# A change to a kernel

A Trainium2 kernel in raw Bass. Each change is traced through the code before it is run; then its result is given, and at the end why.

## The inputs

From the reference program:

~~~python
kernel_name = 'mk_adaln_d1_jaxref_r4_58890e'
_drawn_inputs = setup_inputs
def setup_inputs(seed: int=0):
    np.random.seed(seed)
    _w = jnp.asarray
    def _L0_attn_setup():
        import jax, jax.numpy as jnp
        import numpy as np
        B, T, EMB, HEADS = (4, 512, 256, 16)
        CHUNK = EMB // HEADS
        key = jax.random.key(seed)
        kx, kq, kk, kv, ku = jax.random.split(key, 5)
        s = CHUNK ** (-0.5)
        return {'x': jax.random.normal(kx, (B, T, EMB), jnp.float32), 'Wq': jax.random.normal(kq, (CHUNK, CHUNK), jnp.float32) * s, 'Wk': jax.random.normal(kk, (CHUNK, CHUNK), jnp.float32) * s, 'Wv': jax.random.normal(kv, (CHUNK, CHUNK), jnp.float32) * s, 'Wu': jax.random.normal(ku, (EMB, EMB), jnp.float32) * EMB ** (-0.5), 'bu': jnp.zeros((EMB,), jnp.float32)}
    _L0_attn_in = _L0_attn_setup()
    def _L0_ffn_setup():
        import jax, jax.numpy as jnp
        import numpy as np
        E = 16
        K = 4
        NG = 4
        TG = 2
        SCALE = 2.5
        NORM_TOPK = True
        H = 256
        I = 128
        SH_I = I * 2
        B, S = (2, 512)
        key = jax.random.key(seed)
        ks = jax.random.split(key, 9)
        def w(k, shape, fan_in):
            return jax.random.normal(k, shape, jnp.float32) * (1.0 / np.sqrt(fan_in))
        return {'hidden_states': jax.random.normal(ks[0], (B, S, H), jnp.float32), 'gate_w': w(ks[1], (E, H), H), 'gate_bias': jnp.zeros((E,), jnp.float32), 'Wg': w(ks[2], (E, I, H), H), 'Wu': w(ks[3], (E, I, H), H), 'Wd': w(ks[4], (E, H, I), I), 'Ws_g': w(ks[5], (SH_I, H), H), 'Ws_u': w(ks[6], (SH_I, H), H), 'Ws_d': w(ks[7], (H, SH_I), SH_I)}
    _L0_ffn_in = _L0_ffn_setup()
    _L0_c = _w((lambda *s: np.random.randn(*s).astype(np.float32) * 0.05)(1, 256))
    _L0_wmod = _w((lambda *s: np.random.randn(*s).astype(np.float32) * 0.05)(256, 6 * 256) * 256 ** (-0.5))
    _d = {'L0_attn_x': _L0_attn_in['x'], 'L0_attn_Wq': _L0_attn_in['Wq'], 'L0_attn_Wk': _L0_attn_in['Wk'], 'L0_attn_Wv': _L0_attn_in['Wv'], 'L0_attn_Wu': _L0_attn_in['Wu'], 'L0_attn_bu': _L0_attn_in['bu'], 'L0_ffn_gate_w': _L0_ffn_in['gate_w'], 'L0_ffn_gate_bias': _L0_ffn_in['gate_bias'], 'L0_ffn_Wg': _L0_ffn_in['Wg'], 'L0_ffn_Wu': _L0_ffn_in['Wu'], 'L0_ffn_Wd': _L0_ffn_in['Wd'], 'L0_ffn_Ws_g': _L0_ffn_in['Ws_g'], 'L0_ffn_Ws_u': _L0_ffn_in['Ws_u'], 'L0_ffn_Ws_d': _L0_ffn_in['Ws_d'], 'L0_c': _L0_c, 'L0_wmod': _L0_wmod}
    _x0 = _d['L0_attn_x']
    _d['L0_attn_x'] = jax.random.normal(jax.random.fold_in(jax.random.key(seed), 1), (1, 4096, 256), dtype=_x0.dtype)
    del _x0
    return _d
def setup_inputs(seed=0):
    import zlib
    import numpy as np
    out = dict(_drawn_inputs(seed))
    spreads = {'L0_attn_bu': (0.0, 0.1), 'L0_ffn_gate_bias': (0.0, 0.1)}
    factors = {}
    for name, (base, spread) in spreads.items():
        noise = np.random.default_rng([zlib.crc32(name.encode()), seed]).standard_normal(out[name].shape)
        drawn = base * np.exp(spread * noise) if base else spread * noise
        out[name] = jnp.asarray(drawn.astype(out[name].dtype))
    for name, factor in factors.items():
        out[name] = (out[name] * factor).astype(out[name].dtype)
    return out
~~~

## The kernel

This version passes the check below. Parts that the changes do not touch are left out, as marked.

~~~python
import itertools
from contextlib import ExitStack
import concourse.bass as bass
from concourse import mybir
F32 = mybir.dt.float32
F32R = mybir.dt.float32r
BF16 = mybir.dt.bfloat16
I32 = mybir.dt.int32
ALU = mybir.AluOpType
ACT = mybir.ActivationFunctionType
AX_X = mybir.AxisListType.X
P = 128
T = 4096
D = 256
H = 16
C = D // H
NS = D // P
NT = T // P
BW = 512
NB = T // BW
TPB = BW // P
# ... lines 22 to 25 left out
HG = H // NG4
# ... lines 27 to 32 left out
NG = 4
TG = 2
RSCALE = 2.5
I = 128
U = E + 2
WU = 2 * NS * I + D
EPG = E // NG
XW = D + E + NG
NTILES = (T * TG + NG * (BW - 1)) // BW
# ... lines 42 to 49 left out
        for part in range(3):
            load_k_part(eng, t, d, G, ab, part, c0, c1, which)
def load_k_part(eng, t, d, G, ab, part, c0, c1, which):
    rows = d["ks"][part % 2, HG * C * G:HG * C * (G + 1), c0:c1]
    r0 = RG * ab + C * part
    eng.dma_start(t["K"][G % 2][r0:r0 + C, :, c0:c1].bitcast(F32),
                  rows.rearrange("(p g c) n -> g c p n", g=2, c=C)[ab]).then_inc(which, 16)
def load_q(eng, t, d, n):
    G, j = BLOCKS[n]
    for ab in range(2):
        for part in range(3):
            rows = d["qs"][part // 2, HG * C * G:HG * C * (G + 1), j * BW:(j + 1) * BW]
            r0 = RG * ab + C * part
            eng.dma_start(t["Q"][r0:r0 + C, n % QR, :, :].bitcast(F32),
                          rows.rearrange("(p g c) n -> g c p n", g=2, c=C)[ab]).then_inc(t["s_q"][n % QR], 16)
def stored(eng, t, c):
    eng.wait_ge(t["s_store"][c % 4], 16 * (c // 4 + 1))
def prepare(nc, t, d):
    with ExitStack() as ctx:
        def sb(name, shape, dt):
            return ctx.enter_context(nc.sbuf_tensor(name, shape, dt))
        def sem(name):
            return ctx.enter_context(nc.semaphore(name))
# ... lines 73 to 90 left out
        half = sb("half", [P, NT], F32)
# ... lines 92 to 96 left out
        tp = [ctx.enter_context(nc.psum_tensor(f"tp{i}", [P, BW], F32)) for i in range(2)]
# ... lines 98 to 109 left out
        s_tp, s_hT, s_wbd = sem("transposed"), sem("hT_ready"), sem("wbd_ready")
# ... lines 111 to 114 left out
        with nc.Block() as block:
# ... lines 116 to 142 left out
            def _(pool):
# ... lines 144 to 157 left out
                pool.memset(half[:, :], -0.5).then_inc(s_const, 1)
                pool.wait_ge(s_const, 1)
                def power(g):
                    pool.wait_ge(s_ve, g + 1)
                    c0, c1 = g * GT, (g + 1) * GT
                    pool.tensor_tensor(rstd[:, c0:c1], ve[:, c0:c1], half[:, c0:c1], ALU.pow).then_inc(s_rstd, 1)
# ... lines 164 to 182 left out
            def _(dve):
# ... lines 184 to 197 left out
                def modulation():
                    dve.wait_ge(s_modp, 1)
                    link(dve.tensor_copy(t["mod"][:, 0:4], modp[:, 0:4]))
                    dve.tensor_scalar(t["mod"][:, 2:4], t["mod"][:, 2:4], 1.0, None, ALU.add).then_inc(s_mod, 1)
# ... lines 202 to 219 left out
                def statistics(g):
# ... lines 221 to 228 left out
                    dve.tensor_scalar(ve[:, ts[0]:ts[-1] + 1], mv[:, ts[0]:ts[-1] + 1, 1], EPS, None,
                                      ALU.add).then_inc(s_ve, 1)
                def normalised(b):
                    dve.wait_ge(s_rstd, b // 2 + 1)
                    if b >= 2:
                        dve.wait_ge(s_tp, NS * (b - 1))
# ... lines 235 to 263 left out
            def _(act):
# ... lines 265 to 272 left out
                def modulated(b):
                    for s in range(NS):
                        act.wait_ge(s_tp, NS * b + s + 1)
# ... lines 276 to 286 left out
                for c, (b, s, w) in enumerate(chunks):
# ... lines 288 to 292 left out
                    act.activation(hl[:, c % PR, 0, :], qk[c % QKR][:, :], ACT.Copy).then_inc(s_hi, 1)
# ... lines 294 to 296 left out
            def _(pe):
# ... lines 298 to 306 left out
                def turn(b):
                    pe.wait_ge(s_xn, TPB * (b + 1))
                    for s in range(NS):
# ... lines 310 to 314 left out
                        ins.then_inc(s_tp, 1)
# ... lines 316 to 360 left out
S_RING = 2
# ... lines 362 to 384 left out
def attention_order():
    jobs = []
# ... lines 387 to 399 left out
    ring, sent, asked, weighed = [0], [0], [0], [0]
# ... lines 401 to 407 left out
    def scores(now, most=len(jobs)):
        until = sent[0] + most
        while sent[0] < min(until, len(jobs)) and target(now) >= sent[0] + 1 - 1e-6:
            x, first, last = jobs[sent[0]]
# ... lines 412 to 421 left out
    def closing(now):
        before = len(events)
# ... lines 424 to 490 left out
def attend(nc, t, d):
    with ExitStack() as ctx:
        def sb(name, shape, dt):
            return ctx.enter_context(nc.sbuf_tensor(name, shape, dt))
        def sem(name):
            return ctx.enter_context(nc.semaphore("at_" + name))
# ... lines 497 to 508 left out
        S = [ctx.enter_context(nc.psum_tensor(f"S{i}", [P, 2, BW], F32)) for i in range(S_RING)]
# ... lines 510 to 524 left out
        for kind, e in events:
# ... lines 526 to 532 left out
            def need(name, which, value):
                if value > reached.get(name, 0):
                    reached[name] = value
                    eng.wait_ge(which, value)
# ... lines 537 to 539 left out
        with nc.Block() as block:
# ... lines 541 to 625 left out
            def _(pe):
# ... lines 627 to 634 left out
                for kind, e in events:
# ... lines 636 to 685 left out
                    elif kind == "PV":
# ... lines 687 to 696 left out
                        for a in range(HG):
                            ins = pe.matmul(O[32 * a:32 * a + VC, c0:c1], V[:, G, k, VC * a:VC * (a + 1)],
                                            prob[:, s % NP, a, c0:c1], start=s in FIRST and h == 0,
                                            stop=s in LAST, tile_position=(0, 32 * a),
                                            skip_group_check=True)
                        ins.then_inc(s_pv, 1)
                    elif kind == "MT":
# ... lines 704 to 706 left out
                        pe.transpose(S[slot % S_RING][0:HG * TPB, 0, 0:P], nm[:, n % 2, :],
                                     t["identf"][:, :]).then_inc(s_full, 1)
# ... lines 709 to 717 left out
            def _(act):
                need = needs(act)
                for kind, e in events:
# ... lines 721 to 731 left out
                    elif kind == "X":
# ... lines 733 to 735 left out
                        act.activation(wraw[:, :], ST[i % ST_BANKS][:, 0:D], ACT.Copy).then_inc(s_wl, 16)
                    elif kind == "OD":
# ... lines 738 to 740 left out
                        act.activation(od[:, e % 2, :], O[:, :], ACT.Copy).then_inc(s_od, 1)
# ... lines 742 to 781 left out
def project(nc, t, d, whole):
    with ExitStack() as ctx:
        def sb(name, shape, dt):
            return ctx.enter_context(nc.sbuf_tensor(name, shape, dt))
        def sem(name):
            return whole.enter_context(nc.semaphore(name))
# ... lines 788 to 796 left out
        half = sb("half2", [P, TPB], F32)
# ... lines 798 to 814 left out
        xe = t["xe"]
# ... lines 816 to 832 left out
        def scalar(act):
# ... lines 834 to 836 left out
            def turned(b):
                if b >= 1:
                    act.wait_ge(s_pj, 2 * b)
                for s in range(NS):
                    act.wait_ge(s_tpy, NS * b + s + 1)
                    act.activation(yT[:, s, :], tpy[s][:, :], ACT.Copy).then_inc(s_yT, 1)
# ... lines 843 to 852 left out
            def normed(b):
                for s in range(NS):
                    act.wait_ge(s_tpx, NS * b + s + 1)
                    act.activation(h2[:, b % 2, s, :], tpx[s][:, :], ACT.Copy).then_inc(s_h2, 1)
# ... lines 857 to 870 left out
        def gpsimd(pool):
# ... lines 872 to 879 left out
            pool.memset(half[:, :], -0.5).then_inc(s_half, 1)
# ... lines 881 to 884 left out
            link(pool.tensor_copy(r["earlier"], r["every"]))
# ... lines 886 to 901 left out
            def biased(b):
                pool.wait_ge(s_xg[b], 16)
                pool.tensor_tensor(x_of(b), x_of(b), t["gab"][:, D:2 * D].unsqueeze(1).broadcast_to([P, TPB, D]),
                                   ALU.add).then_inc(s_xb, 1)
# ... lines 906 to 913 left out
        def vector(dve):
# ... lines 915 to 933 left out
            def residual(b):
                dve.wait_ge(s_xb, b + 1)
                for i in range(2):
                    dve.wait_ge(s_pj, 2 * b + i + 1)
                    x = x_of(b)[:, 2 * i:2 * i + 2, :]
                    dve.tensor_tensor(x, x, pj[i][:, :].rearrange("p (a n) -> p a n", a=2),
                                      ALU.add).then_inc(s_x1r, 1)
# ... lines 941 to 950 left out
                dve.tensor_scalar(ve[:, b % 2, :], mv[:, b % 2, :, 1], EPS, None, ALU.add).then_inc(s_ve, 1)
            def modulated(b):
                rows = xe[:, TPB * b:TPB * b + TPB, 0:D]
# ... lines 954 to 960 left out
                dve.tensor_tensor(rows, rows, t["modB"][:, 0, :].unsqueeze(1).broadcast_to([P, TPB, D]),
                                  ALU.add).then_inc(s_xn, 1)
# ... lines 963 to 976 left out
            route(6 * NT)
            dve.nop().then_inc(s_rows, 1)
        def tensor(pe):
            def turn(b):
                for s in range(NS):
                    if b >= 1:
                        pe.wait_ge(s_yT, NS * (b - 1) + s + 1)
                    for i in range(TPB):
                        ins = pe.transpose(tpy[s][:, i * P:(i + 1) * P],
                                           t["y"][:, TPB * b + i, s * P:(s + 1) * P], t["identf"][:, :])
# ... lines 987 to 998 left out
            def normed(b):
                pe.wait_ge(s_xn, b + 1)
                for s in range(NS):
                    if b >= 1:
                        pe.wait_ge(s_h2, NS * (b - 1) + s + 1)
                    for i in range(TPB):
                        ins = pe.transpose(tpx[s][:, i * P:(i + 1) * P],
                                           xe[:, TPB * b + i, s * P:(s + 1) * P], t["identf"][:, :])
# ... lines 1007 to 1034 left out
QT = 4 * TPB
def routing_space(buf):
    sizes = (("sc0", QT * E), ("sc1", QT * E), ("sfc", QT * E), ("left", QT * E), ("earlier", P), ("every", P),
             ("first_row", QT * NG), ("chosen0", QT * NG), ("chosen1", QT * NG), ("gs", QT * NG), ("grank", QT * NG),
             ("gtmp", QT * NG), ("place", QT * NG), ("top", QT * 8), ("wsum", QT), ("both", QT), ("later", QT),
             ("carry", 3 * NG), ("bias", E), ("steps8", NB), ("upto4", NG * NG), ("tile_no", NTILES),
             ("tile_16", NTILES), ("ntile", NG), ("cum", NG), ("skip", NTILES), ("row_f", NTILES))
# ... lines 1042 to 1053 left out
    r["past"] = flat[:, 0:NTILES * NG].rearrange("p (t e) -> p t e", e=NG)
    r["over"] = flat[:, NTILES * NG:NTILES * NG + NG * NB].rearrange("p (e n) -> p e n", n=NB)
    r["all_g"] = flat[:, NTILES * NG + NG * NB:NTILES * NG + NG * NB + NTILES]
    return r
def choose(dve, t, g, s_mask):
# ... lines 1059 to 1062 left out
        ins = dve.memset(grank[:, :, i:i + 1], float(NG - 1 - i))
    yield ins
    yield dve.tensor_tensor(sfc, score, r["bias"].unsqueeze(1).broadcast_to([P, QT, E]), ALU.add)
# ... lines 1066 to 1075 left out
    yield dve.tensor_tensor(gs, gs, gtmp, ALU.add)
    for k in range(1, NG):
        m = NG - k
        yield dve.tensor_tensor(gtmp[:, :, 0:m], gs[:, :, 0:m], gs[:, :, k:NG], ALU.is_ge)
        yield dve.tensor_tensor(grank[:, :, k:NG], grank[:, :, k:NG], gtmp[:, :, 0:m], ALU.add)
        yield dve.tensor_tensor(grank[:, :, 0:m], grank[:, :, 0:m], gtmp[:, :, 0:m], ALU.subtract)
    dve.tensor_scalar(mask, grank, float(TG) - 0.5, None, ALU.is_lt).then_inc(s_mask, 1)
    dve.wait_ge(s_mask, 1)
    yield dve.tensor_tensor(g4, g4, mask.unsqueeze(3).broadcast_to([P, QT, NG, E // NG]), ALU.mult)
    yield dve.tensor_scalar(gtmp, mask, -1.0, -MASKED, ALU.add, ALU.mult)
    yield dve.tensor_tensor(g4, g4, gtmp.unsqueeze(3).broadcast_to([P, QT, NG, E // NG]), ALU.add)
    for i in range(QT):
        ins = dve.max(top[:, i, :], sfc[:, i, :])
# ... lines 1089 to 1091 left out
        ins = dve.match_replace(left[:, i, :], top[:, i, :], sfc[:, i, :], MASKED)
# ... lines 1093 to 1095 left out
    yield dve.tensor_reduce(wsum, score, AX_X, ALU.add)
    yield dve.tensor_scalar(wsum, wsum, 1e-20, None, ALU.add)
    yield dve.reciprocal(wsum, wsum)
    yield dve.tensor_scalar(wsum, wsum, RSCALE, None, ALU.mult)
    xe = t["xe"][:, g * QT:(g + 1) * QT, :]
    dve.tensor_tensor(xe[:, :, D:D + E], score, wsum.unsqueeze(2).broadcast_to([P, QT, E]), ALU.mult)
    slots = xe[:, :, D + E:XW]
    yield dve.tensor_copy(slots[:, :, 0], t["token2"][:, g * QT:(g + 1) * QT])
    for k in range(1, NG):
        yield dve.tensor_tensor(slots[:, :, k], slots[:, :, k - 1], mask[:, :, k - 1], ALU.add)
def count_places(pe, t, g, out):
# ... lines 1107 to 1109 left out
    return pe.matmul(out[:, QT * NG:2 * QT * NG], r["every"], mask, start=False, stop=True, skip_group_check=True)
def place_rows(dve, t, g, counted):
    r = t["routing"]
    place, both, later = r["place"], r["both"], r["later"]
# ... lines 1114 to 1117 left out
    while step < QT:
        dve.tensor_copy(b[:, 0:step, :], a[:, 0:step, :])
        yield dve.tensor_tensor(b[:, step:QT, :], a[:, step:QT, :], a[:, 0:QT - step, :], ALU.add)
# ... lines 1121 to 1123 left out
    dve.tensor_tensor(carry[:, g + 1, :], carry[:, g, :], a[:, QT - 1, :], ALU.add)
    yield dve.tensor_tensor(place, within, r["first_row"], ALU.add)
    yield dve.tensor_tensor(place[:, 1:QT, :], place[:, 1:QT, :], a[:, 0:QT - 1, :], ALU.add)
    if g:
        yield dve.tensor_tensor(place, place, carry[:, g, :].unsqueeze(1).broadcast_to([P, QT, NG]), ALU.add)
    yield dve.tensor_tensor(place, place, r["chosen"][g], ALU.mult)
    yield dve.tensor_reduce(both, place, AX_X, ALU.add)
    yield dve.tensor_reduce(later, place, AX_X, ALU.max)
    yield dve.tensor_tensor(both, both, later, ALU.subtract)
    rows = t["rows"][:, g * QT:(g + 1) * QT, :]
    dve.tensor_copy(rows[:, :, 0], both)
    yield dve.tensor_copy(rows[:, :, 1], later)
def tile_table(dve, t):
    r = t["routing"]
    over, ntile, upto4, cum, past = (r[k] for k in ("over", "ntile", "upto4", "cum", "past"))
# ... lines 1139 to 1141 left out
    yield dve.tensor_reduce(ntile, over, AX_X, ALU.add)
    yield dve.tensor_tensor(upto4, upto4, ntile.unsqueeze(1).broadcast_to([P, NG, NG]), ALU.mult)
    yield dve.tensor_reduce(cum, upto4, AX_X, ALU.add)
    yield dve.tensor_tensor(past, r["tile_no"].unsqueeze(2).broadcast_to([P, NTILES, NG]),
                            cum.unsqueeze(1).broadcast_to([P, NTILES, NG]), ALU.is_ge)
    yield dve.tensor_reduce(r["all_g"], past, AX_X, ALU.add)
    yield dve.tensor_scalar(t["tile_g"][:, :], r["all_g"], float(NG - 1), None, ALU.min)
    dve.tensor_scalar(t["tile_unit"][:, :], t["tile_g"][:, :], float(EPG), None, ALU.mult)
    dve.scalar_tensor_tensor(out=t["tile_cw"][:, :], in0=t["tile_g"][:, :], scalar=float(EPG),
                             in1=r["tile_16"], op0=ALU.mult, op1=ALU.add)
    yield dve.tensor_tensor(past, past, ntile.unsqueeze(1).broadcast_to([P, NTILES, NG]), ALU.mult)
    yield dve.tensor_reduce(r["skip"], past, AX_X, ALU.add)
    yield dve.tensor_tensor(r["skip"], r["tile_no"], r["skip"], ALU.subtract)
    yield dve.tensor_scalar(r["row_f"], r["all_g"], float(T), None, ALU.mult)
# ... lines 1156 to 1171 stand in the diff
    jobs = [("S", b) for b in range(FIRST_S)] + [("R", r) for r in range(NTILES)] \
        + [("S", b) for b in range(FIRST_S, NB)]
    job_of = {job: q for q, job in enumerate(jobs)}
    items, ends = [], []
    for q, (kind, x) in enumerate(jobs):
        n = 2 if kind == "S" else EPG
        items += [(q, k, k == n - 1) for k in range(n)]
        ends.append(len(items))
# ... lines 1180 to 1197 stand in the diff
        def sb(name, shape, dt):
            return ctx.enter_context(nc.sbuf_tensor(name, shape, dt))
        def sem(name):
            return ctx.enter_context(nc.semaphore("ex_" + name))
        whi, wlo, xe = t["whi"], t["wlo"], t["xe"]
        xs = sb("xs", [P, TPB, XW], F32)
        xb = xs[:, :, 0:D]
        hhi = sb("hhi", [P, 2, NS, BW], F32R)
        hlo = sb("hlo", [P, 2, NS, BW], F32R)
# ... lines 1207 to 1222 stand in the diff
        idt = sb("idt", [P, 4, TPB], I32)
# ... lines 1224 to 1236 stand in the diff
        s_wu, s_wd, s_gx, s_pre, s_ab, s_sum = sem("up_copied"), sem("down_copied"), sem("gated"), sem("started"), sem("pair_a"), sem("summed")
        s_route, s_mask, s_table = sem("router_chain"), sem("chosen"), sem("table_ready")
        s_sig, s_x1, s_rows = t["s_sig"], t["s_x1"], t["s_rows"]
        def needs(eng):
            reached = {}
            def need(name, which, value):
                if value > reached.get(name, 0):
                    reached[name] = value
                    eng.wait_ge(which, value)
            return need
        with nc.Block() as block:
            @block.sync
            def _(sp):
                project_sync(sp)
                need = needs(sp)
                def load_block(b):
                    need("pre", s_pre, b)
                    if b == FIRST_S:
                        need("tp", s_tp, written[("C", job_of[("R", NTILES - 1)])])
                        need("idt", s_idt, NTILES)
                    sp.dma_start(xb, d["x1"][b].rearrange("p (i c) -> p i c", c=D)).then_inc(s_xb, 16)
# ... lines 1258 to 1265 stand in the diff
                    row = sp.value_load(t["tile_row"][0:1, r:r + 1], min_val=0, max_val=NG * T)
                    sp.dma_start(xs[:, :, :], d["lists"][bass.ds(row, BW), :].rearrange("(i p) c -> p i c", p=P)
                                 ).then_inc(s_xs, 16)
                def weights(r):
                    need("tpf", s_tpf, use_of[("C", job_of[("R", r)])] + 1)
                    sp.dma_start(d["cwt"][E * r:E * r + E, :], zw[:, :]).then_inc(s_cws, 16)
                    if r + 1 < NTILES:
                        load_tile(r + 1)
                    need("cws", s_cws, 16 * (r + 1))
                    row = sp.value_load(t["tile_cw"][0:1, r:r + 1], min_val=0, max_val=E * NTILES - EPG)
                    for k in range(EPG):
                        need("cu", s_cu, EPG * (r - 1) + k + 1)
# ... lines 1278 to 1284 stand in the diff
                    sp.dma_start(yab[h % ring], d["yr"][BW * h:BW * (h + 1), :].rearrange(
                        "(i p k) c -> p i (k c)", p=P, k=2)).then_inc(s_yab[h % ring], 16)
                def store(b):
                    need("sum", s_sum, 2 * b + 2)
                    sp.dma_start(d["out"][TPB * b:TPB * b + TPB, :, :].rearrange("i p c -> p i c"),
                                 xe[:, TPB * b:TPB * b + TPB, 0:D]).then_inc(s_out, 16)
# ... lines 1291 to 1297 left out
                for r in range(NTILES):
# ... lines 1299 to 1307 left out
                need("out", s_out, 16 * NB)
            @block.gpsimd
            def _(pool):
                project_gpsimd(pool)
                need = needs(pool)
                def copy_up(m):
# ... lines 1314 to 1318 left out
                    for part, w in enumerate((whi, wlo)):
                        pool.tensor_copy(wup[:, m % 2, part, :],
                                         w[:, m % EPG:E - EPG + m % EPG + 1, :][:, bass.ds(unit, 1), 0:2 * NS * I].rearrange(
                                             "p a n -> p (a n)")).then_inc(s_wu, 1)
                def copy_down(m):
                    if m >= 2:
                        need("d", s_d, tile_items[m - 2] + 1)
                    unit = units[m // EPG]
                    for part, w in enumerate((whi, wlo)):
                        pool.tensor_copy(wdn[:, m % 2, part, :],
# ... lines 1329 to 1341 stand in the diff
                units = {}
                def pick_unit(m):
                    if m % EPG == 0:
                        r = m // EPG
                        units[r] = pool.value_load(t["tile_unit"][0:1, r:r + 1], min_val=0, max_val=E - EPG)
                last = EPG * NTILES - 1
                pick_unit(0)
                copy_up(0)
                for m in range(last + 1):
                    if m < last:
# ... lines 1352 to 1361 left out
                for i in range(2, TPB):
                    send(NTILES - 2, i)
                for i in range(TPB):
                    send(NTILES - 1, i)
            @block.tensor
            def _(pe):
                project_tensor(pe)
                need = needs(pe)
                def turn(q):
                    kind, x = jobs[q]
                    if kind == "R":
                        need("xs", s_xs, 16 * (x + 1))
                    need("tpf", s_tpf, use_of[("T", q)])
                    for half in range(NS):
                        for i in range(TPB):
                            rows = xe[:, TPB * x + i, :] if kind == "S" else xs[:, i, :]
                            ins = pe.transpose(tp[:, half, i * P:(i + 1) * P], rows[:, half * P:(half + 1) * P],
                                               t["identf"][:, :])
                        ins.then_inc(s_tp, 1)
                def turn_weights(q):
                    need("tpf", s_tpf, use_of[("C", q)])
# ... lines 1383 to 1396 stand in the diff
                        need("tpf", s_tpf, use_of[("T", q)] + 1)
                    if jobs[q][0] == "R":
                        m = tile_items.index(it)
                        need("wu", s_wu, 2 * (m + 1))
# ... lines 1401 to 1403 left out
                    for gate, bank in ((0, hg[it % 2]), (1, hu[it % 2])):
                        m = 0
                        for half in range(NS):
                            c0 = (gate * NS + half) * I
                            for w, h in ((parts[0], hhi), (parts[0], hlo), (parts[1], hhi)):
                                ins = pe.matmul(bank[:, :], w[:, c0:c0 + I], h[:, q % 2, half, :],
                                                start=(m == 0), stop=(m == 5))
                                m += 1
                    ins.then_inc(s_u, 1)
# ... lines 1413 to 1430 stand in the diff
                need("mask", s_mask, 1)
                count_places(pe, t, 1, counted).then_inc(s_tp, 1)
                need("w0", t["s_w"][0], 16 * 4)
# ... lines 1434 to 1451 stand in the diff
                need = needs(act)
                def high(q):
                    if q >= 2:
                        need("u", s_u, ends[q - 2])
                    for half in range(NS):
# ... lines 1457 to 1467 stand in the diff
                    act.activation(zw[:, :], tp[0:E, 0, :], ACT.Copy).then_inc(s_tpf, 1)
                high(0)
                high(1)
                for it, (q, k, last) in enumerate(items):
                    need("u", s_u, it + 1)
                    need("act", s_act, it - 1)
                    act.activation(sg[:, it % 2, :], hg[it % 2][:, :], ACT.Silu).then_inc(s_sg, 1)
                    if it >= 2:
                        need("d", s_d, it - 1)
# ... lines 1477 to 1491 stand in the diff
                need = needs(dve)
                def low(q):
                    if q >= 2:
                        need("u", s_u, ends[q - 2])
                    for half in range(NS):
                        need("hi", s_hi, NS * q + half + 1)
                        ins = dve.tensor_tensor(hlo[:, q % 2, half, :], tp[:, half, :], hhi[:, q % 2, half, :],
                                                ALU.subtract)
                    ins.then_inc(s_tpf, 1)
                def slots(r):
# ... lines 1502 to 1505 left out
                        scalar=t["tile_g"][:, r:r + 1], in1=xs[:, :, D + E:XW],
                        op0=ALU.is_equal, op1=ALU.mult).then_inc(s_pick, 1)
                    need("pick", s_pick, r + 1)
                    need("idt", s_idt, r - 1)
# ... lines 1510 to 1545 stand in the diff
                    dve.tensor_tensor(rows, rows, yab[h % ring][:, :, D:2 * D], ALU.add).then_inc(s_sum, 1)
                steps = [0]
                def link(ins):
                    steps[0] += 1
# ... lines 1550 to 1554 left out
                need("tp", s_tp, written[("L", 0)])
                for ins in place_rows(dve, t, 1, counted):
                    link(ins)
                dve.nop().then_inc(s_tpf, 1)
# ... lines 1559 to 1564 left out
                for it, (q, k, last) in enumerate(items):
                    kind, x = jobs[q]
                    if kind == "S" and k == 0 and q < final:
                        begin(x)
                    need("u", s_u, it + 1)
                    up = hu[it % 2][:, :]
                    if kind == "R":
                        need(f"cwb{k}", s_cwb[k], 16 * (x + 1))
                        m = tile_items.index(it)
                        dve.tensor_tensor(up, up, cwb[:, k, :], ALU.mult).then_inc(s_cu, 1)
                        need("cu", s_cu, m + 1)
                    need("sg", s_sg, it + 1)
                    dve.tensor_tensor(sg[:, it % 2, :], sg[:, it % 2, :], up, ALU.mult).then_inc(s_pr, 1)
                    need("ahi", s_ahi, it + 1)
                    if it >= 2:
                        need("d", s_d, it - 1)
# ... lines 1581 to 1592 stand in the diff
                for h in range(HALVES):
                    combine(h)
def build(nc, d):
    with ExitStack() as ctx:
        def sb(c, name, shape, dt):
            return c.enter_context(nc.sbuf_tensor(name, shape, dt))
        t = {}
# ... lines 1600 to 1606 stand in the diff
        t["beyond"] = big[:, NT * D:NT * XW]
        t["y"] = big[:, 0:NT * D].rearrange("p (i n) -> p i n", n=D)
        t["xe"] = big[:, :].rearrange("p (i n) -> p i n", n=XW)
        with ExitStack() as mid:
            t["gab"] = sb(mid, "gab", [P, 2 * D], F32)
            t["modB"] = sb(mid, "modB", [P, 2, D], F32)
            with ExitStack() as early:
# ... lines 1614 to 1619 left out
                t["s_piece"] = [early.enter_context(nc.semaphore(f"k0_in{i}")) for i in range(3)]
                t["s_store"] = [early.enter_context(nc.semaphore(f"parts_out{i}")) for i in range(4)]
                t["s_q"] = [early.enter_context(nc.semaphore(f"q_in{i}")) for i in range(QR)]
                t["s_ones"] = [early.enter_context(nc.semaphore(f"k{i}_ones")) for i in range(2)]
                t["V"] = sb(early, "V", [P, NG4, NT, HG * VC], F32)
# ... lines 1625 to 1627 left out
            t["cwb"] = ctx.enter_context(nc.sbuf_tensor("cwb", [P, EPG * BW], F32, side="right"))
            t["routing"] = routing_space(t["cwb"])
            for name, shape, dt in (("token2", [P, NT], F32), ("rows", [P, NT, TG], I32), ("group4", [P, NG], F32),
                                    ("tile_g", [P, NTILES], F32), ("tile_unit", [P, NTILES], I32),
                                    ("tile_row", [P, NTILES], I32), ("tile_cw", [P, NTILES], I32)):
                t[name] = ctx.enter_context(nc.sbuf_tensor(name, shape, dt, side="right"))
            for name in ("whi", "wlo"):
                t[name] = ctx.enter_context(nc.sbuf_tensor(name, [P, U, WU], F32R, side="right"))
            stages = project(nc, t, d, ctx)
        experts(nc, t, d, *stages)
_OUT = ((1, T, D), "float32")
def kernel(**inputs):
# ... lines 1640 to 1664 left out
    d["yr"] = nc.dram_tensor("yr", [2 * T + BW, D], F32).ap()
    d["cwt"] = nc.dram_tensor("cwt", [E * NTILES, BW], F32).ap()
# ... lines 1667 to 1671 left out
~~~

## The check

Each version is built for the chip and then run in the instruction-level simulator with its race detector on. The run must end, and the outputs must be finite and agree with the reference within bounds. A version can fail by a data race, a semaphore race, a deadlock, NaN or inf, wrong values, a read of memory that it has not written, or a refusal by the build. The simulator fills memory that was never written with NaN and refuses most reads of bytes that still belong to an earlier tile.

## Change 1, to the kernel above

~~~diff
--- before.py
+++ after.py
@@ -1156,16 +1156,13 @@
     yield dve.scalar_tensor_tensor(out=r["row_f"], in0=r["skip"], scalar=float(BW), in1=r["row_f"],
                                    op0=ALU.mult, op1=ALU.add)
     yield dve.tensor_scalar(t["tile_row"][:, :], r["row_f"], float(NG * T), None, ALU.min)
-def sent_upto(m):
-    return 16 * 2 * TG * (m // 3 + 1)
 def scatter(pool, t, d, g):
     for n in range(QT * g, QT * (g + 1)):
-        m = n // 2
-        if m >= 2 and n % 2 == 0:
-            pool.wait_ge(t["s_sent"][(m - 2) % 3], sent_upto(m - 2))
+        if n and n % TPB == 0:
+            pool.wait_ge(t["s_sent"], 16 * TG * n)
         for k in range(TG):
             pool.indirect_dma_start(d["lists"], bass.IndirectOffsetOnAxis(ap=t["rows"][:, n, k:k + 1], axis=0),
-                                    t["xe"][:, n, :], None).then_inc(t["s_sent"][m % 3], 16)
+                                    t["xe"][:, n, :], None).then_inc(t["s_sent"], 16)
 FIRST_S = 7
 HALVES = 2 * NB
 def experts(nc, t, d, project_sync, project_scalar, project_gpsimd, project_vector, project_tensor):
@@ -1180,18 +1177,13 @@
     item_of = {(q, k): it for it, (q, k, last) in enumerate(items)}
     tile_items = [it for it, (q, k, last) in enumerate(items) if jobs[q][0] == "R"]
     final = len(jobs) - 1
-    def back_at(q):
-        return 0 if q + 1 == final else 1 if jobs[q + 1][0] == "S" else 2
     weighed_at = {("R", q + 1): 1 for q in range(len(jobs) - 1) if jobs[q + 1][0] == "R"}
     uses = [("L", 0), ("T", 0)]
     for q, k, last in items:
         if k == 0 and q + 1 < len(jobs):
             uses.append(("T", q + 1))
-        if q and k == back_at(q - 1):
-            uses.append(("B", q - 1))
         if ("R", q + 1) in weighed_at and weighed_at["R", q + 1] == k:
             uses.append(("C", q + 1))
-    uses.append(("B", len(jobs) - 1))
     use_of = {use: n for n, use in enumerate(uses)}
     written = {use: n + 1 + sum(x[0] == "T" for x in uses[:n + 1]) for n, use in enumerate(uses)}
     with ExitStack() as ctx:
@@ -1207,16 +1199,15 @@
         sg = sb("sg", [P, 2, BW], F32)
         ahi = sb("ahi", [P, 2, BW], F32R)
         alo = sb("alo", [P, 2, BW], F32R)
-        z = sb("z", [P, NS, BW], F32)
         zw = sb("zw", [E, BW], F32)
-        yo = sb("yo", [P, TPB, D], F32)
+        yo = sb("yo", [P, 2, TPB, D], F32)
         cwb = t["cwb"][:, :].rearrange("p (k n) -> p k n", n=BW)
         wst = sb("wst", [P, 2 * 2 * WU], F32R)
         wup = wst[:, 0:8 * NS * I].rearrange("p (a b n) -> p a b n", a=2, b=2)
         wdn = wst[:, 8 * NS * I:4 * WU].rearrange("p (a b n) -> p a b n", a=2, b=2)
         yab = [cwb[:, 0:2, :], cwb[:, 2:4, :]]
         yab += [wst[:, i * 4 * D:(i + 1) * 4 * D].bitcast(F32).rearrange("p (i n) -> p i n", i=2) for i in range(3)]
-        yab += [yo[:, :, :].rearrange("p i n -> p (i n)").rearrange("p (i n) -> p i n", i=2)]
+        yab += [yo[:, 0, :, :].rearrange("p i n -> p (i n)").rearrange("p (i n) -> p i n", i=2)]
         ring = len(yab)
         pick = sb("pick", [P, TPB, NG], F32)
         slot = sb("slot", [P, 2, TPB], F32)
@@ -1224,13 +1215,13 @@
         tp = ctx.enter_context(nc.psum_tensor("tpe", [P, NS, BW], F32))
         hg = [ctx.enter_context(nc.psum_tensor(f"hg{i}", [P, BW], F32)) for i in range(2)]
         hu = [ctx.enter_context(nc.psum_tensor(f"hu{i}", [P, BW], F32)) for i in range(2)]
-        ya = ctx.enter_context(nc.psum_tensor("ya", [P, NS, BW], F32))
+        ya = ctx.enter_context(nc.psum_tensor("ya", [P, TPB, D], F32))
         counted = tp[:, 0, 0:2 * QT * NG]
-        tok = tp[:, :, :].rearrange("p s (i n) -> p (s i) n", n=D)
         s_xs, s_xb, s_cws = sem("tile_in"), sem("block_in"), sem("cw_out")
         s_cwb = [sem(f"cw_in{k}") for k in range(EPG)]
         s_yab = [sem(f"pair_in{i}") for i in range(6)]
-        s_sc, s_out, s_part = sem("rows_out"), sem("block_out"), sem("part_taken")
+        s_sc = [sem(f"rows_out{i}") for i in range(2)]
+        s_out, s_took = sem("block_out"), sem("block_taken")
         s_tp, s_tpf, s_hi = sem("turned"), sem("turned_read"), sem("high")
         s_u, s_d, s_sg, s_pr, s_ahi, s_act = sem("up"), sem("down"), sem("silu"), sem("product"), sem("act_high"), sem("act_low")
         s_cu, s_z, s_pick, s_slot, s_idt = sem("weighted_up"), sem("z_ready"), sem("picked"), sem("slot_sum"), sem("slots")
@@ -1258,8 +1249,7 @@
                 def load_tile(r):
                     if r == 0:
                         need("pre", s_pre, FIRST_S)
-                        for m in range(2 * NB):
-                            need(f"sent{m % 3}", t["s_sent"][m % 3], sent_upto(m))
+                        need("sent", t["s_sent"], 16 * TG * NT)
                     else:
                         need("tp", s_tp, written[("C", job_of[("R", r - 1)])])
                         need("idt", s_idt, r)
@@ -1278,7 +1268,8 @@
                         src = d["cwt"][k:E * NTILES - EPG + k + 1, :][bass.ds(row, 1), :]
                         sp.dma_start(cwb[:, k, :], src.broadcast_to([P, BW])).then_inc(s_cwb[k], 16)
                 def load_pair(h):
-                    need("sc", s_sc, 16 * TPB * NTILES)
+                    for i in range(2):
+                        need(f"sc{i}", s_sc[i], 16 * TPB * ((NTILES + 1 - i) // 2))
                     need("cu", s_cu, EPG * NTILES)
                     need("d", s_d, ends[job_of[("R", NTILES - 1)]])
                     need("sum", s_sum, h - ring + 1)
@@ -1329,13 +1320,10 @@
                                          w[:, m % EPG:E - EPG + m % EPG + 1, :][:, bass.ds(unit, 1), 2 * NS * I:WU].rearrange(
                                              "p a n -> p (a n)")).then_inc(s_wd, 1)
                 def send(r, i):
-                    if r == NTILES - 1 and i < TPB - 1:
-                        need("part", s_part, i + 1)
-                    else:
-                        need("tpf", s_tpf, use_of[("B", job_of[("R", r)])] + 1)
+                    need("z", s_z, 2 * r + i // 2 + 1)
                     need("idt", s_idt, r + 1)
                     pool.indirect_dma_start(d["yr"], bass.IndirectOffsetOnAxis(ap=idt[:, r % 4, i:i + 1], axis=0),
-                                            yo[:, i, :], None).then_inc(s_sc, 16)
+                                            yo[:, r % 2, i, :], None).then_inc(s_sc[r % 2], 16)
                 need("rows", s_rows, 2)
                 scatter(pool, t, d, 1)
                 need("table", s_table, 1)
@@ -1383,14 +1371,6 @@
                     for i in range(TPB):
                         ins = pe.transpose(tp[0:E, 0, i * P:(i + 1) * P], xs[:, i, D:D + E], t["identf"][:, :])
                     ins.then_inc(s_tp, 1)
-                def back(q):
-                    need("z", s_z, NS * (q + 1))
-                    need("tpf", s_tpf, use_of[("B", q)])
-                    for i in range(TPB):
-                        for half in range(NS):
-                            ins = pe.transpose(tok[:, i, half * P:(half + 1) * P], z[:, half, i * P:(i + 1) * P],
-                                               t["identf"][:, :])
-                    ins.then_inc(s_tp, 1)
                 def up(it):
                     q, k, last = items[it]
                     if k == 0:
@@ -1413,18 +1393,22 @@
                 def down(it):
                     q, k, last = items[it]
                     need("act", s_act, it + 1)
-                    if k == 0:
-                        need("z", s_z, NS * q)
+                    before, x = jobs[q - 1]
+                    if k == 0 and q and before == "S":
+                        need("took", s_took, x + 1)
                     if jobs[q][0] == "R":
                         m = tile_items.index(it)
                         need("wd", s_wd, 2 * (m + 1))
                         parts = wdn[:, m % 2, 0, :], wdn[:, m % 2, 1, :]
                     else:
                         parts = whi[:, E + k, 2 * NS * I:WU], wlo[:, E + k, 2 * NS * I:WU]
-                    for half in range(NS):
+                    for i in range(TPB):
+                        if k == 0 and q and before == "R" and i % 2 == 0:
+                            need("z", s_z, 2 * x + i // 2 + 1)
                         for m, (w, a) in enumerate(((parts[0], ahi), (parts[0], alo), (parts[1], ahi))):
-                            ins = pe.matmul(ya[:, half, :], w[:, half * P:(half + 1) * P], a[:, it % 2, :],
-                                            start=(k == 0 and m == 0), stop=(last and m == 2))
+                            ins = pe.matmul(ya[:, i, :], a[:, it % 2, i * P:(i + 1) * P], w,
+                                            start=(k == 0 and m == 0 and i % 2 == 0), stop=(last and m == 2),
+                                            skip_group_check=True)
                     ins.then_inc(s_d, 1)
                 need("sig", s_sig, 2)
                 need("rows", s_rows, 1)
@@ -1434,18 +1418,13 @@
                 turn(0)
                 for it, (q, k, last) in enumerate(items):
                     up(it)
-                    if q and 0 < k == back_at(q - 1):
-                        back(q - 1)
                     if it:
                         down(it - 1)
                     if k == 0 and q + 1 < len(jobs):
                         turn(q + 1)
-                    if q and k == 0 == back_at(q - 1):
-                        back(q - 1)
                     if weighed_at.get(("R", q + 1)) == k:
                         turn_weights(q + 1)
                 down(len(items) - 1)
-                back(len(jobs) - 1)
             @block.scalar
             def _(act):
                 project_scalar(act)
@@ -1457,11 +1436,12 @@
                         need("tp", s_tp, written[("T", q)] - 1 + half)
                         act.activation(hhi[:, q % 2, half, :], tp[:, half, :], ACT.Copy).then_inc(s_hi, 1)
                 def collect(q):
+                    kind, x = jobs[q]
                     need("d", s_d, ends[q])
-                    if q:
-                        need("tp", s_tp, written[("B", q - 1)])
-                    for half in range(NS):
-                        act.activation(z[:, half, :], ya[:, half, :], ACT.Copy).then_inc(s_z, 1)
+                    if x >= 2:
+                        need(f"sc{x % 2}", s_sc[x % 2], 16 * TPB * (x // 2))
+                    for i in range(0, TPB, 2):
+                        act.activation(yo[:, x % 2, i:i + 2, :], ya[:, i:i + 2, :], ACT.Copy).then_inc(s_z, 1)
                 def weights(q):
                     need("tp", s_tp, written[("C", q)])
                     need("cws", s_cws, 16 * jobs[q][1])
@@ -1477,15 +1457,12 @@
                     need("pr", s_pr, it + 1)
                     act.activation(ahi[:, it % 2, :], sg[:, it % 2, :], ACT.Copy).then_inc(s_ahi, 1)
                     if k == 0:
-                        if jobs[q][0] == "R":
+                        if q and jobs[q - 1][0] == "R":
                             collect(q - 1)
                         if 0 < q < len(jobs) - 1:
                             high(q + 1)
-                        if q and jobs[q][0] == "S":
-                            collect(q - 1)
                     if weighed_at.get(("R", q + 1)) == k:
                         weights(q + 1)
-                collect(len(jobs) - 1)
             @block.vector
             def _(dve):
                 project_vector(dve)
@@ -1510,36 +1487,26 @@
                     dve.tensor_reduce(slot[:, r % 2, :], pick[:, :, :], AX_X, ALU.add).then_inc(s_slot, 1)
                     need("slot", s_slot, r + 1)
                     if r >= 4:
-                        need("sc", s_sc, 16 * TPB * (r - 3))
+                        need(f"sc{r % 2}", s_sc[r % 2], 16 * TPB * ((r - 2) // 2))
                     dve.tensor_copy(idt[:, r % 4, :], slot[:, r % 2, :]).then_inc(s_idt, 1)
                 def begin(b):
                     rows = xe[:, TPB * b:TPB * b + TPB, 0:D]
                     need("tp", s_tp, written[("T", job_of[("S", b)])])
-                    for m in (2 * b, 2 * b + 1):
-                        need(f"sent{m % 3}", t["s_sent"][m % 3], sent_upto(m))
+                    need("sent", t["s_sent"], 16 * TG * TPB * (b + 1))
                     dve.tensor_tensor(rows, rows, t["gbB"][:, :].unsqueeze(1).broadcast_to([P, TPB, D]),
                                       ALU.mult).then_inc(s_gx, 1)
                     need("xb", s_xb, 16 * (b + 1))
                     need("gx", s_gx, b + 1)
                     dve.tensor_tensor(rows, rows, xb, ALU.add).then_inc(s_pre, 1)
                 def take(q):
-                    kind, x = jobs[q]
-                    need("tp", s_tp, written[("B", q)])
-                    if kind == "S":
-                        need("pre", s_pre, x + 1)
-                        rows = xe[:, TPB * x:TPB * x + TPB, 0:D]
-                        dve.tensor_tensor(rows, rows, tok, ALU.add).then_inc(s_tpf, 1)
-                    else:
-                        need("sc", s_sc, 16 * TPB * x)
-                        if x < NTILES - 1:
-                            dve.tensor_copy(yo[:, :, :], tok).then_inc(s_tpf, 1)
-                        else:
-                            for i in range(TPB):
-                                ins = dve.tensor_copy(yo[:, i, :], tok[:, i, :])
-                                ins.then_inc(s_part if i < TPB - 1 else s_tpf, 1)
+                    x = jobs[q][1]
+                    rows = xe[:, TPB * x:TPB * x + TPB, 0:D]
+                    need("d", s_d, ends[q])
+                    need("pre", s_pre, x + 1)
+                    dve.tensor_tensor(rows, rows, ya[:, :, :], ALU.add).then_inc(s_took, 1)
                 def combine(h):
                     rows = xe[:, 2 * h:2 * h + 2, 0:D]
-                    need("tpf", s_tpf, use_of[("B", job_of[("S", h // 2)])] + 1)
+                    need("took", s_took, h // 2 + 1)
                     need(f"yab{h % ring}", s_yab[h % ring], 16 * (h // ring + 1))
                     dve.tensor_tensor(rows, rows, yab[h % ring][:, :, 0:D], ALU.add).then_inc(s_ab, 1)
                     need("ab", s_ab, h + 1)
@@ -1581,12 +1548,12 @@
                     dve.tensor_tensor(alo[:, it % 2, :], sg[:, it % 2, :], ahi[:, it % 2, :].bitcast(F32),
                                       ALU.subtract).then_inc(s_act, 1)
                     if k == 0:
+                        if q and jobs[q - 1][0] == "S":
+                            take(q - 1)
                         if 0 < q < len(jobs) - 1:
                             low(q + 1)
                             if jobs[q + 1][0] == "R":
                                 slots(jobs[q + 1][1])
-                    if q and k == back_at(q - 1):
-                        take(q - 1)
                     if q == final and k == 0:
                         begin(x)
                 take(final)
@@ -1600,7 +1567,7 @@
         t["identf"] = sb(ctx, "identf", [P, P], F32)
         t["mod"] = sb(ctx, "mod", [P, 4], F32)
         t["gbB"] = sb(ctx, "gbB", [P, D], F32)
-        t["s_sent"] = [ctx.enter_context(nc.semaphore(f"rows_sent{i}")) for i in range(3)]
+        t["s_sent"] = ctx.enter_context(nc.semaphore("rows_sent"))
         t["s_w"] = [ctx.enter_context(nc.semaphore(f"weights_in{i}")) for i in range(2)]
         big = sb(ctx, "big", [P, NT * XW], F32)
         t["h2"] = big[:, 0:NT * D].rearrange("p (b s n) -> p b s n", s=NS, n=BW)
~~~

### Trace

1. Hunks in order.
   - `scatter`: three `s_sent` semaphores become one, waited on at every fourth `n`.
   - Job tables: `back_at` and the "B" uses of `tp` go.
   - Buffers: `z` goes, `yo` becomes `[P,2,TPB,D]`, and `yab[5]` is `yo[:,0]`.
   - PSUM and semaphores: `ya` is `[P,TPB,D]`. `tok` and `s_part` go, `s_sc` splits by tile parity, and `s_took` is new.
   - `load_tile` and `load_pair` have new waits. `send` waits on `s_z` and reads `yo[r%2]`.
   - PE: `back` goes, and `down` has activations as stationary and the weight as moving operand.
   - ACT: `collect` runs for R jobs only and writes `yo`.
   - DVE: `slots`, `begin`, `take` and `combine` have new waits, and `take` runs for S jobs only.
   - `build`: one `rows_sent`.

2. Constants: T=4096, BW=512, TPB=4, NT=32, EPG=4. NTILES = (8192+2044)//512 = 19. The jobs are S0..S6, R0..R18, S7, so `final` = 26.

3. Can increments from a later block meet a wait on the single `s_sent`? Each n adds 32. At n=4 Pool waits for 128, at n=16 for 512 and at n=28 for 896, always every DMA issued so far. `begin(b)` waits for 128(b+1). Block b+1's DMAs are issued only after Pool has seen that same value, so the count is exact. `load_tile(0)` waits for 1024 = 16·2·32, the total.

4. `s_sc` parity. `collect` for tile x waits for 64·(x//2). x=2 gives 64 (tile 0), x=3 gives 64 (tile 1) and x=18 gives 576 (nine even tiles, 0..16). Tile x's own sends follow its `s_z`, after that wait, so increments of one parity never mix between tiles.
   `slots(r)` reuses `idt[r%4]` from tile r-4. r=4 gives 64·1, r=5 gives 64·1 and r=18 gives 64·8 (tiles 0..14), each ending at tile r-4.
   `load_pair` waits for 64·10 and 64·9, which are 10 even and 9 odd tiles, the full totals.

5. The `tp` ring without "B". PE's order is `turn(q+1)` at k=0 and `turn_weights(q+1)` at k=1, the order in which `uses` is appended. Each use gets one `s_tpf`: L from `dve.nop()`, T from `low`, C from `weights`. `turn` adds two `s_tp`, the others one, which agrees with `n + 1 + sum(T)`. The removed `take` increments leave together with the removed entries, so the numbering stays consistent.

6. The new matmul. `ya[:, i, :]` receives `a[:, it%2, i*P:(i+1)*P]`.T @ `w`. The stationary operand is [128 hidden, 128 tokens], the moving operand [128 hidden, 256], and the output [128 tokens, 256], 1 KiB. `WU` = 768, so `512:WU` is 256 wide, and each `wdn` part has (3072-2048)/4 = 256. The contraction is over hidden units on both sides and the result is already by token, so dropping the back transpose is consistent. The three hi/lo products are the old ones.

7. Does `start` only for even i lose the odd half? Banks hold pairs (0,1) and (2,3). At k=0 the i=0, m=0 matmul clears the bits of the whole bank. It sets columns 0..255, and m=1,2 add to them. The i=1, m=0 matmul has no `start`, finds clear bits and overwrites, which is what the Trainium skill's PSUM page states for a later group on disjoint columns. All 128 partitions are written, so no stale quadrant part remains. k≥1 has no `start` and adds everywhere. No later start comes within the job, so the partial sums stay whole.

8. Reuse of `ya`. For an R predecessor, i=0 waits z ≥ 2x+1 and i=2 waits 2x+2. `collect` reads `ya[:, i:i+2, :]`, exactly one bank per increment, so PE may write bank 0 while ACT reads bank 1 without collision. For an S predecessor `down` waits took ≥ x+1 before any write. `take` reads both banks after d ≥ ends[q]. R0 after S6 waits took 7, and S7 after R18 waits z 37 and 38. At q=0 `jobs[-1]` is unpacked, but the guard `and q` keeps it unused.

9. Is every output taken? DVE handles S0..S6 at the next k=0 and S7 with `take(final)`. ACT handles R0..R17 at the next R job's k=0 and R18 at job 26's k=0. `s_z` rises only there, giving 38. `send(r,i)` asks for 2r+i//2+1, the half that holds slice i.

10. Deadlock at a boundary, item it with k=0. PE runs `up(it)`, `down(it-1)`, then `turn(q+1)`. ACT writes `ahi` for it, and `collect(q-1)` waits for `down(it-1)`, which needs activations of it-1 and, in an R job, Pool's `wd` copies. DVE's `take` has the same dependency. The next `down(it)` comes after `up(it+1)`, whose hi/lo blocks were made in the preceding job.
    `collect(x)` also needs all sends of tile x-2. The in-loop `send` calls are left out. The printed tail leaves only two slices of tile 17 and all of tile 18. The old `take` demanded all sends up to x-1 before its increment, at k=2 of the same job; the new demand is two tiles back. `s_z` also arrives earlier than the old "B" release, so no cycle appears.

11. `yo` reuse: tile x overwrites `yo[x%2]` after tile x-2's sends finish, by step 4. `yab[5]` is 1024 floats per partition, and its load waits for both full `s_sc` totals. Space: `z` frees 4096 B and `yo` gains 4096 B, a net of zero. `ya` still takes two banks.

12. Can sends of neighbouring tiles collide in `yr`? Formerly `take` waited for all earlier sends; now tiles x-1 and x may be in flight together. Real slots are unique destination rows. Padding may go to the extra `BW` rows, where tiles 17 and 18 could name the same row. The filling of those slots is in omitted lines, so no repetition is established. Those rows are never loaded either, since `load_pair` ends at row 8192. Values are safe; a reported write-write race remains a residual risk.

13. Operand legality: `take` has one PSUM and one SBUF input, ACT copies PSUM to SBUF, and Pool reads only SBUF. `combine` waits took ≥ h//2+1 and its partner sum as before. `begin(7)` precedes `take(final)`, and `pre` ≥ 8 is asked for.

14. Weighing: no certain fault was found. The riskiest new access is the shared-bank accumulation in `ya`, closed by `start=(k == 0 and m == 0 and i % 2 == 0)` with the per-bank z waits. Second is the overlap of sends on padding rows, which the printed lines do not show to be a conflict. The version is expected to pass.

Verdict before the run: it passes the check (chance of passing: 77 in 100).

### Result

The version failed with a data race.

~~~text
RaceCondition: Single-core race (core 0)
WRITE(yr) without proper synchronization with prior op WRITE(yr) that updates ex_rows_out0 to 576, but this WRITE only waited on ex_rows_out0 >= 512. Both are SDMA packets (numbered per (queue, engine) ring, over the whole run, in the order their producers registered them): prior is packet #131 on SWDGE queue 0 (qPoolDynamic) engine 14; current is packet #135 on SWDGE queue 0 (qPoolDynamic) engine 14: same ring (engine 14), but no packet from #131 up to (not including) #135 carries DMB or WB, and a bit on the later packet itself orders nothing before it. Remedy: DMB or WB on the earlier packet [cut]
Prior Instruction I-26549 :  PL DMACopy out=[dt.float32@yr_set:[[256, 8704], [1, 256]]] in=[dt.float32@yo_set+768:[[2048, 128], [1, 256]], dt.int32@idt_set+3:[[16, 128], [1, 1]], R[Pool_last_index_26547]] queue=qPoolDynamic mode=Copy oob_is_err=True cce_op=AluOpType.bypass single_packet=False ant_dge_precooked=False  update:S[ex_rows_out0]+=16
Current Instruction I-26619 :  PL DMACopy out=[dt.float32@yr_set:[[256, 8704], [1, 256]]] in=[dt.float32@yo_set+1792:[[2048, 128], [1, 256]], dt.int32@idt_set+7:[[16, 128], [1, 1]], R[Pool_last_index_26617]] queue=qPoolDynamic mode=Copy oob_is_err=True cce_op=AluOpType.bypass single_packet=False ant_dge_precooked=False  update:S[ex_rows_out1]+=16
~~~

## Trying a fix

Step 12 found it: I-26549 is tile 16's slice 3 (`ex_rows_out0` to 576), I-26619 tile 17's (updating `ex_rows_out1`), which waited only for 512, tile 14's end. Likely they share a padding row of `yr`. `send` must await tile r-1's full count.

~~~diff
--- before.py
+++ after.py
@@ -1322,4 +1322,6 @@
                 def send(r, i):
                     need("z", s_z, 2 * r + i // 2 + 1)
+                    if r:
+                        need(f"sc{(r - 1) % 2}", s_sc[(r - 1) % 2], 16 * TPB * ((r - 1) // 2 + 1))
                     need("idt", s_idt, r + 1)
                     pool.indirect_dma_start(d["yr"], bass.IndirectOffsetOnAxis(ap=idt[:, r % 4, i:i + 1], axis=0),
~~~

Tile 17 now waits for 64·9 = 576 on `s_sc[0]`, so neighbouring tiles' writes to `yr` are ordered, as the old `take` ordered them. The main risk is deadlock if the left-out loop issued a slice of tile r before all of tile r-1. The old wait already excluded that order, and the printed tail keeps it. No space changes; a fault hidden near the tail remains possible. Chance of passing: 88 in 100.

The patched version passed the check.

The run confirms that waiting for tile r-1's full count before `send(r, i)` removes the reported race; the patched version was not run on a chip. It does not show which rows coincide, so the padding row stays likely. The patch cures the fault and keeps both halves of `yo`. It gives up the overlap of neighbouring tiles' sends, also where their rows differ.

## Why change 1 failed

By the message and the Trainium skill's page "DMA: Bandwidth & Descriptors", sharing an engine or queue does not order two writes; a completion wait does. Before the change, `need("sc", s_sc, 16 * TPB * x)` in `take`, ahead of the increments that `send` awaited, supplied it. If the shared rows are at or past 8192, `load_pair` never reads them and a chip's output is unharmed; the slot values are not printed, so harm is unclear (not run).

The trace in hindsight. Step 12 reached the place: "tiles x-1 and x may be in flight together". It then held that "no repetition is established" and called the race a residual risk, though the check fails any race, read or not.

The printed sizes made repetition certain, so "no repetition is established" is false. The sends of 19 tiles name 19·512 = 9728 rows, and `yr` has 2·4096+512 = 8704. An index outside it would be an error (`oob_is_err=True`). The sizes alone do not tell which tiles repeat a row.

The clamps show one such case. `tile_row` is clamped with `float(NG * T), None, ALU.min`, and `tile_g` with `float(NG - 1)`. Any two tiles past the used lists therefore load the same rows and group, and obtain the same slots. The reported pair is tiles 16 and 17, though. The 8192 listed rows fill 16 tiles only if every group's count is a multiple of 512. Otherwise tile 16 is still in use, and the row that it shares with tile 17 would come from slots that are not printed. `yr` has only `BW` spare rows, one tile's worth, for the 1536 padding slots of 19 tiles.

Step 10 noted that "The old `take` demanded all sends up to x-1", but weighed it for deadlock only and never as the ordering of the `yr` writes. Step 4 proved the counts for reuse of `yo` and `idt`, which says nothing about the DRAM destination. "Values are safe" in step 12 was unproved, since the slot values are not printed. Step 14 ranked the PSUM accumulation above this; the patched version passed with that accumulation unchanged.

To carry over. When a staging buffer in front of an indirect scatter is doubled and its reuse wait is relaxed, check what that wait also ordered at the destination: successive scatters that may name the same rows, padding included, need a completion wait between them.
